# A change to a kernel

A Trainium2 kernel in raw Bass. Each change is traced through the code before it is run; then its result is given, and at the end why.

## The inputs

From the reference program:

~~~python
kernel_name = 'mk_seq_postln_d1_jaxref_r8_38e36b'
~~~

The reference program's inputs, by name, type and shape:

~~~text
L0_attn_x: float32 [32, 256, 128]
L0_attn_in_proj_w: float32 [512, 128]
L0_attn_in_proj_b: float32 [512]
L0_attn_conv_w: float32 [256, 1, 4]
L0_attn_conv_b: float32 [256]
L0_attn_A_log: float32 [256, 16]
L0_attn_B_param: float32 [256, 16]
L0_attn_C_param: float32 [256, 16]
L0_attn_log_dt: float32 [256]
L0_attn_out_proj_w: float32 [128, 256]
L0_attn_out_proj_b: float32 [128]
L0_ffn_shared_w1: float32 [256, 128]
L0_ffn_shared_w2: float32 [128, 256]
L0_ffn_expert_w1: float32 [8, 256, 128]
L0_ffn_expert_w2: float32 [8, 128, 256]
L0_ffn_router_w: float32 [8, 128]
L0_ffn_ln_gamma: float32 [128]
L0_ffn_ln_beta: float32 [128]
~~~

## The kernel

This version passes the check below. Parts that the changes do not touch are left out, as marked.

~~~python
from contextlib import ExitStack
import concourse.bass as bass
from concourse import mybir
F32 = mybir.dt.float32
I32 = mybir.dt.int32
ALU = mybir.AluOpType
ACT = mybir.ActivationFunctionType
AX = mybir.AxisListType
P = 128
BATCH, SEQ, DM = 32, 256, 128
TOK = BATCH * SEQ
DI = 256
NH = DI // P
NST = 16
L = 32
CH = SEQ // L
NC = BATCH * CH
NI = 32
TAPS = 4
BLK = 512
NBLK = TOK // BLK
BB = BLK // SEQ
CB = BLK // L
TB = BLK // P
NT = TOK // P
NE = 8
FF = 256
FH = FF // P
# ... lines 29 to 37 stand in the diff
READY = tuple(t - NE + 1 if t < NT else NPOS for t in R_TILE[1:])
FIRST = (0, *READY[:-1])
PAGES = 72
# ... lines 41 to 55 stand in the diff
            return ctx.enter_context(nc.sbuf_tensor(name, shape, dt))
        def sem(name):
            return ctx.enter_context(nc.semaphore(name))
        banks = ctx.enter_context(nc.psum_tensor("bank", [P, 4096], F32))
        bank = [banks[:, 512 * n:512 * (n + 1)] for n in range(8)]
        u_reg = sb("u_reg", [P, NH * NI * NC])
        t_reg = sb("t_reg", [P, NT * ROW])
        e_reg = sb("e_reg", [P, NH * NI * P])
        o_reg = sb("o_reg", [P, NH * NI * P])
        work = sb("work", [P, 7200])
        u_all = u_reg[:, :].rearrange("p (a h g i c) -> p a h g i c", a=HALVES, h=NH, i=NI, c=2)
        toep = t_reg[:, 0:NH * NI * P].rearrange("p (h i m) -> p h i m", h=NH, i=NI)
        enter = e_reg[:, :].rearrange("p (h i m) -> p h i m", h=NH, i=NI)
        leave = o_reg[:, :].rearrange("p (h i m) -> p h i m", h=NH, i=NI)
# ... lines 70 to 80 left out
        gate = [[work[:, 1024 + 512 * (2 * r + h):1536 + 512 * (2 * r + h)] for h in range(NH)] for r in range(2)]
        yT = [[work[:, 3072 + 512 * (2 * r + h):3584 + 512 * (2 * r + h)] for h in range(NH)] for r in range(3)]
        late = sb("late", [P, 2048])
# ... lines 84 to 105 left out
        pages_at = sb("pages_at", [P, PAGES], I32)
        ident = sb("ident", [P, P])
        decay = sb("decay", [P, NI])
        first_mask = sb("first_mask", [P, BATCH, CH])
        stats = [sb(f"stats{r}", [P, TB, 6]) for r in range(2)]
        mv = sb("mv", [P, NT, 2])
# ... lines 112 to 119 stand in the diff
        w_tap3 = logits[:, 0:4, :].rearrange("p e t -> p (e t)")
        slot = sb("slot", [P, NT], I32)
        weights_at = sb("weights_at", [P, PAGES], I32)
        sc = u_reg
        dt_ = sc[:, 0:2]
        a_ = sc[:, 8:40].rearrange("p (h n) -> p h n", h=NH)
        db = sc[:, 40:72].rearrange("p (h n) -> p h n", h=NH)
        wk = sc[:, 72:104].rearrange("p (h n) -> p h n", h=NH)
        aexp = sc[:, 104:136].rearrange("p (h n) -> p h n", h=NH)
        t_rev = sc[:, 136:168]
        t_fwd = sc[:, 168:200]
        pw_r = sc[:, 256:1280].rearrange("p (h n t) -> p h n t", h=NH, n=NST)
        pw_f = sc[:, 1280:2304].rearrange("p (h n t) -> p h n t", h=NH, n=NST)
        pw = sc[:, 256:2304]
# ... lines 134 to 146 stand in the diff
        w1T = u_reg[:, 0:GW]
        w2T = u_reg[:, GW:2 * GW]
        scales = sb("scales", [P, 96])
        WR = [FH * (1 + NE), 1 + NE]
        WD = [DM, FF]
        scale = [scales[:, 0:18], scales[:, 18:27]]
        above = [scales[:, 32:50], scales[:, 50:59]]
        below = [scales[:, 64:82], scales[:, 82:91]]
        WC = 5
# ... lines 156 to 177 left out
        rel, before, inside = part(288, 8), part(296, 8), part(304, 8)
# ... lines 179 to 182 left out
        wide8 = late[:, 512:512 + NE * MAXT].rearrange("p (e t) -> p e t", e=NE)
        lead = {n: late[:, at:at + NE * n] for n, at in ((24, 704), (20, 896))}
        e8, qv, lead2 = late[:, 1120:1128], late[:, 1128:1129], late[:, 1136:1152]
        tri = late[:, 1792:1920]
        ones = late[:, 1920:2048]
# ... lines 188 to 206 stand in the diff
        @block.sync
        def _(sp):
            for dst, src in ((logdt, log_dt), (alog, a_log), (bpar, b_par), (cpar, c_par), (w_nat, in_w_nat)):
                sp.dma_start(dst, src).then_inc(S["params_in"], 16)
            for k in range(NBLK):
# ... lines 212 to 217 stand in the diff
            for k in range(NBLK):
                if k < 2:
                    sp.wait_ge(S["a_mm"], NBLK - 1 + k)
                else:
                    sp.wait_ge(S["c_x2"], k - 1)
# ... lines 223 to 231 stand in the diff
                    n2 = nat[1].rearrange("p (e f) -> p e f", f=FF)
                    sp.dma_start(n1[:, 0, :, :], sw1.rearrange("(h p) d -> p h d", p=P)).then_inc(S["w_in1"], 16)
                    for e in range(NE):
                        sp.dma_start(n1[:, 1 + e, :, :], ew1[e].rearrange("(h p) d -> p h d", p=P)).then_inc(S["w_in1"], 16)
                    sp.wait_ge(S["b_y"], W_AT)
# ... lines 237 to 242 stand in the diff
                    if j % LOAD == 0 and j <= FIRST[b] < j + LOAD:
                        sp.wait_ge(S["r_dve"], r_at(b, 28))
                    if j == FIRST[b]:
                        sp.wait_ge(S[f"scat{b}"], 16 * TB * ROUTE[b])
                if j % LOAD == 0:
                    sp.load(page_regs, pages_at[0:1, j:j + LOAD])
                at = sp.snap(page_regs[j % LOAD], min_val=0, max_val=PAGES - 1)
                if j >= ZS:
                    sp.wait_ge(S["d_t"], (j - ZS) // LOAD + 1)
                if j >= ZN:
                    sp.wait_ge(S["d_f"], j - ZN + 1)
# ... lines 254 to 259 stand in the diff
        def _(pe):
            mm = nc.tensor.matmul
            pe.wait_ge(S["params_in"], 16 * NPAR)
            pe.wait_ge(S["w3_s"], NH)
            pe.wait_ge(S["consts"], 8)
            for h in range(NH):
                last = nc.tensor.transpose(bank[7][:, h * P:(h + 1) * P], w_nat[:, h, :], ident[:, :])
            last.then_inc(S["w3_t"], 1)
            for k in range(NBLK):
# ... lines 269 to 272 left out
                for h in range(NH):
                    mm(bank[2 * (k % 2) + h][:, :], w_in[:, h * P:(h + 1) * P], xT_sb[k % 2],
                       start=True, stop=True).then_inc(S["a_x1"], 1)
                if k == 0:
                    pe.wait_ge(S["w3_c"], 1)
                for h in range(NH):
# ... lines 279 to 287 stand in the diff
                if not peel:
                    pe.wait_ge(S["b_h"], i - 1)
                for h in range(NH):
                    last = mm(halved(bank[4 + r]), enter[:, h, bass.ds(i, 1), :].rearrange("p a m -> p (a m)"),
                              u_all[:, :, h, :, i, :],
                              start=(h == 0), stop=(h == NH - 1))
                last.then_inc(S["b_s"], 1)
            def outputs(i, r, peel, then):
# ... lines 296 to 303 left out
                for h in range(NH):
                    ov = bank[2 * r + h][:, 0:NC].rearrange("p (b c) -> p b c", c=CH)
                    last = mm(ov[:, :, 1:CH], leave[:, h, bass.ds(i, 1), :].rearrange("p a m -> p (a m)"),
# ... lines 307 to 330 left out
            def x2(k):
# ... lines 332 to 336 left out
                for h in range(NH):
                    last = mm(bank[h][:, :], w_in[:, DI + h * P:DI + (h + 1) * P], xT_sb[k % 2], start=True, stop=True)
                last.then_inc(S["c_x2"], 1)
            def out_tile(k, j):
                at = 1024 + 1024 * (k % 2) + 512 * (j // 2) + XW * (j % 2)
                return banks[:, at:at + XW]
            def project(k):
                pe.wait_ge(S["c_xb"], k + 1)
                if k == 0:
                    pe.wait_ge(S["params_late"], 16 * 5)
                    pe.wait_ge(S["g_ext"], 2)
# ... lines 348 to 355 stand in the diff
                    for h in range(NH):
                        last = mm(out_tile(k, j), yT[k % 3][h][:, cols], w_ext[:, h, :], start=False, stop=(h == NH - 1))
                last.then_inc(S["c_out"], 1)
            def count(b):
                pe.wait_ge(S["r_dve"], r_at(b, 5))
# ... lines 361 to 370 left out
            def turn_w(g):
# ... lines 372 to 375 left out
                for m in range(4):
                    last = nc.tensor.transpose(bank[7][:, m * P:(m + 1) * P], tern_block(4 * g + m)[0], ident[:, :])
# ... lines 378 to 391 left out
            def turn(g):
                if g >= 2:
                    pe.wait_ge(S["d_h"], g - 1)
                for j in range(LOAD * g, min(LOAD * (g + 1), NPOS)):
                    pe.wait_ge(S[f"d_in{j % ZS}"], 16 * (j // ZS + 1))
                    last = nc.tensor.transpose(bank[g % 2][:, j % LOAD * P:(j % LOAD + 1) * P], zs[j % ZN][:, 0:DM], ident[:, :])
                last.then_inc(S["d_t"], 1)
            def up(j):
                g, m = divmod(j, LOAD)
                pe.wait_ge(S["d_h"], g + 1)
                if j >= 3:
                    pe.wait_ge(S["d_act"], j - 2)
# ... lines 404 to 412 stand in the diff
                pe.wait_ge(S["d_act"], j + 1)
                if D_PREV[j] >= 0:
                    pe.wait_ge(S["d_f"], D_PREV[j] + 1)
                if D_BANK[j] == 6:
                    pe.wait_ge(S["r_dve"], r_at(NB - 1, 28))
                for h in range(FH):
                    mm(bank[D_BANK[j]][:, 0:DM], hs[j % 4][:, h * P:(h + 1) * P], w2T[:, h * P:(h + 1) * P],
# ... lines 420 to 426 stand in the diff
            turn(0)
            pe.wait_ge(S["c_z"], NT)
            pe.wait_ge(S["c_lg"], NBLK)
            for j in range(NPOS + 2):
                if j < NPOS:
                    up(j)
                if j % LOAD == 0 and j // LOAD + 1 < NG:
# ... lines 434 to 441 left out
        def _(act):
            af = nc.scalar.activation
# ... lines 444 to 450 left out
            def evac(k):
# ... lines 452 to 454 left out
                for h in range(NH):
                    act.wait_ge(S["a_x1"], NH * k + h + 1)
                    af(x1p[k % 2][h][:, :, TAPS - 1:], bank[2 * (k % 2) + h][:, :].rearrange("p (b t) -> p b t", b=BB),
                       ACT.Identity, bias=in_b_sb[:, h:h + 1]).then_inc(S["a_evac"], 1)
            def first_tap(k, h):
                act.wait_ge(S["a_evac"], NH * k + h + 1)
                if k:
                    act.wait_ge(S["a_add"], NH * (k - 1) + h + 1)
                af(tmp[h].rearrange("p (b t) -> p b t", b=BB), x1p[k % 2][h][:, :, 0:SEQ], ACT.Copy,
                   scale=conv_w_sb[:, h, 0:1]).then_inc(S["a_tmp"], 1)
            act.wait_ge(S["consts"], 8)
            act.wait_ge(S["tb_dve"], 7)
            act.wait_ge(S["w3_t"], 1)
            af(w_tap3, bank[7][:, 0:DI], ACT.Copy).then_inc(S["w3_c"], 1)
# ... lines 469 to 484 stand in the diff
                for h in range(NH):
                    act.wait_ge(S["a_add"], NH * k + h + 1)
                    af(acc[k % 3][h], acc[k % 3][h], ACT.Silu, bias=tap_bias[:, h:h + 1]).then_inc(S["a_silu"], 1)
# ... lines 488 to 501 stand in the diff
                    af(u_all[:, :, h, :, bass.ds(i, 1), :].rearrange("p a g x c -> p a g (x c)"), halved(bank[2 * r + h]),
                       ACT.Copy).then_inc(S["b_evac"], 1)
            with act.Fori(0, NI // 2) as j:
                b_evac(j * 2, 0)
                b_evac(j * 2 + 1, 1)
# ... lines 507 to 514 stand in the diff
                for h in range(NH):
                    af(gate[k % 2][h], bank[h][:, :], ACT.Silu, bias=in_b_sb[:, 2 + h:3 + h]).then_inc(S["c_gate"], 1)
            def add_out_bias(k):
                act.wait_ge(S[f"cT_in{k % 2}"], 16 * (k // 2 + 1))
                if k >= 3:
                    act.wait_ge(S["c_out"], k - 2)
                af(xb[k % 3], xT_sb[k % 2], ACT.Identity, bias=outb).then_inc(S["c_xb"], 1)
            def out_tile(k, j):
                at = 1024 + 1024 * (k % 2) + 512 * (j // 2) + XW * (j % 2)
                return banks[:, at:at + DM]
            def normalise(k):
# ... lines 526 to 529 left out
                for j in range(TB):
                    t = TB * k + j
                    af(z_rows[:, t, 0:DM], out_tile(k, j), ACT.Identity, bias=nb[:, t:t + 1],
                       scale=kk[:, t:t + 1]).then_inc(S["c_z"], 1)
# ... lines 534 to 567 left out
            def keep_h(g):
                act.wait_ge(S["d_t"], g + 1)
                if g >= 2:
                    act.wait_ge(S["d_up"], min(LOAD * (g - 1), NPOS))
                else:
                    act.wait_ge(S["c_ytr"], NH * NBLK)
                cols = slice(0, P * min(LOAD, NPOS - LOAD * g))
                af(hb[g % 2][:, cols], bank[g % 2][:, cols], ACT.Identity, bias=bet, scale=gam).then_inc(S["d_h"], 1)
            def hidden(j):
                act.wait_ge(S["d_up"], j + 1)
                if j >= 4:
# ... lines 579 to 590 stand in the diff
                    hidden(j)
                    if j % LOAD == 0 and j // LOAD + 1 < NG:
                        keep_h(j // LOAD + 1)
                if j == 1:
                    exponentials(NB - 1)
                if j >= LAG:
                    finish(j - LAG)
        @block.vector
        def _(dve):
            v = nc.vector
            n_tb = [0]
            def table(ins):
                ins.then_inc(S["tb_dve"], 1)
                n_tb[0] += 1
# ... lines 605 to 637 left out
            def conv(k):
# ... lines 639 to 641 left out
                for n, tap in enumerate((2, 1)):
                    for h in range(NH):
# ... lines 644 to 648 left out
                        prev = bank[4 + 2 * (k % 2) + h][:, :].rearrange("p (b t) -> p b t", b=BB) if n == 0 else av
                        v.scalar_tensor_tensor(out=av, in0=x1p[k % 2][h][:, :, tap:tap + SEQ],
                                               scalar=conv_w_sb[:, h, tap:tap + 1], in1=prev, op0=ALU.mult,
                                               op1=ALU.add).then_inc(S["a_conv"], 1)
            conv(0)
            settled()
# ... lines 655 to 665 stand in the diff
                dve.wait_ge(S["tb_zero_dve"], 2)
                for h in range(NH):
                    for q in range(4):
                        rows = slice(32 * q, 32 * q + 32)
                        v.tensor_copy(enter[rows, h, :, 32 * q + 16 * h:32 * q + 16 * h + 16],
                                      etr[rows, h, :, :].rearrange("p n i -> p i n")).then_inc(S["tb_place_dve"], 1)
            def spread(k):
# ... lines 673 to 679 stand in the diff
            for k in range(NBLK):
                if k + 1 < NBLK:
                    conv(k + 1)
# ... lines 683 to 685 left out
            def scan(i, r, peel):
                dve.wait_ge(S["b_s"], i + 1)
                dve.wait_ge(S["b_d0"], i + 1)
                if not peel:
                    dve.wait_ge(S["b_y"], i - 1)
                v.tensor_tensor_scan(states[r], decay_row[r], bank[4 + r][:, 0:NC], 0.0, ALU.mult,
                                     ALU.add).then_inc(S["b_h"], 1)
            scan(0, 0, True)
# ... lines 694 to 701 stand in the diff
            n_w = [0]
            def w_step(make):
                if n_w[0]:
# ... lines 705 to 707 left out
            def w_scale(n, c):
                cols, rows = chunk(n, c)
# ... lines 710 to 717 left out
            def w_compare(n, c, low):
                cols, rows = chunk(n, c)
# ... lines 720 to 731 left out
            for i in range(12, NI):
# ... lines 733 to 743 left out
                if i >= W_AT:
                    for n in range(2 * (i - W_AT), 2 * (i - W_AT) + 2):
                        stage, c = divmod(n, WC)
# ... lines 747 to 750 left out
                        elif stage == 3 or stage == 4:
                            w_compare(1, c, stage == 4)
            def gather(k, h):
                if k >= 3:
                    dve.wait_ge(S["c_out"], k - 2)
                v.transpose(yT[k % 3][h].rearrange("p (g c t) -> p g c t", c=2, t=L),
                            u_all[:, k // HB, h, CB // 2 * (k % HB):CB // 2 * (k % HB + 1), :, :].rearrange("p g i c -> p g c i"))\
                    .then_inc(S["c_ytr"], 1)
# ... lines 759 to 765 stand in the diff
            n_r = [0]
            def r(ins):
                ins.then_inc(S["r_dve"], 1)
                n_r[0] += 1
# ... lines 770 to 801 left out
            def place_rows(b, s):
                t0, t1 = R_TILE[b], R_TILE[b + 1]
                n = t1 - t0
                hot, run, at = (route_rows(m, b) for m in range(3))
# ... lines 806 to 859 left out
            def queue_pages(b, s):
# ... lines 861 to 873 left out
                elif s == 26:
                    r(v.tensor_tensor(queue, queue, both, ALU.add))
                    if final:
                        dve.wait_ge(S["r_dve"], n_r[0])
                        r(v.tensor_tensor(queue[:, 0:1], queue[:, 0:1], unused_q, ALU.add))
                elif s == 27:
                    r(v.tensor_scalar(diag[:, 0, :], ident[:, :], queue[:, 0:1], None, ALU.mult))
                    r(v.tensor_scalar(diag[:, 1, :], ident[:, :], queue[:, 1:2], None, ALU.mult))
                elif s == 28:
# ... lines 883 to 889 stand in the diff
                    first_choice(b, s)
                elif s <= 22:
                    place_rows(b, s)
                else:
                    queue_pages(b, s)
                assert n_r[0] == r_at(b, s), (b, s, n_r[0])
# ... lines 896 to 919 left out
            def shift_and_logits(k):
                dve.wait_ge(S["c_k"], k + 1)
                cols = slice(TB * k, TB * (k + 1))
                for n in range(2):
                    t = TB * k + 2 * n
                    ins = v.tensor_tensor(logits[:, :, t:t + 2].rearrange("p e t -> p t e"), out_pair(k, n)[:, :, DM:XW],
# ... lines 926 to 943 left out
            for k in range(NBLK):
# ... lines 945 to 948 left out
                if k + 3 < NBLK:
                    gather(k + 3, 0)
                beside(k, 10)
                if k + 3 < NBLK:
# ... lines 953 to 970 stand in the diff
                if j >= FR:
                    dve.wait_ge(S["d_y"], j - FR + 1)
                v.scalar_tensor_tensor(out=fb[j % FR], in0=zs[j % ZN][:, 0:DM], scalar=zs[j % ZN][:, DM + 2:DM + 3],
                                       in1=bank[D_BANK[j]][:, 0:DM], op0=ALU.mult, op1=ALU.add).then_inc(S["d_f1"], 1)
            def add_routed(j):
                g, m = divmod(j, LOAD)
                dve.wait_ge(S["d_f1"], j + 1)
                v.scalar_tensor_tensor(out=fb[j % FR], in0=bank[D_BANK[j]][:, DM:2 * DM],
                                       scalar=zs[j % ZN][:, DM + 1:DM + 2], in1=fb[j % FR], op0=ALU.mult,
# ... lines 980 to 1010 stand in the diff
                in_between(j, 0)
                if j >= 1:
                    row_stats(j - 1)
                in_between(j, 1)
                if j < NPOS:
                    add_routed(j)
                in_between(j, 2)
# ... lines 1018 to 1031 stand in the diff
            g.memset(work[:, 1024:3096], 0.0).then_inc(S["consts"], 1)
            g.iota(t_rev, pattern=[[-1, L]], base=L - 1, channel_multiplier=0,
                   allow_small_or_imprecise_dtypes=True).then_inc(S["consts"], 1)
            g.iota(t_fwd, pattern=[[1, L]], base=1, channel_multiplier=0,
                   allow_small_or_imprecise_dtypes=True).then_inc(S["consts"], 1)
            g.memset(ident[:, :], 0.0).then_inc(S["consts"], 1)
            g.memset(first_mask[:, :, :], 1.0).then_inc(S["consts"], 1)
            g.memset(half_neg[:, :], -0.5).then_inc(S["consts"], 1)
            g.memset(half_pos[:, :], 0.5)
            pool.wait_ge(S["consts"], 6)
            g.memset(first_mask[:, :, 0:1], 0.0).then_inc(S["consts"], 1)
            g.affine_select(out=ident[:, :], in_=ident[:, :], compare_op=ALU.not_equal, fill=1.0, base=0,
# ... lines 1044 to 1055 stand in the diff
                    pool.wait_ge(S["a_conv"], 4 * k + 2 + h + 1)
                    g.tensor_tensor(acc[k % 3][h], acc[k % 3][h], tmp[h], ALU.add).then_inc(S["a_add"], 1)
                if k < 2:
# ... lines 1059 to 1069 stand in the diff
                g.tensor_tensor(decay_row[r], first_mask[:, :, :].rearrange("p b c -> p (b c)"),
                                decay[:, bass.ds(i, 1)].broadcast_to([P, NC]), ALU.mult).then_inc(S["b_d0"], 1)
            pool.wait_ge(S["a_tr"], NH * NBLK)
            pool.wait_ge(S["consts"], 8)
# ... lines 1074 to 1104 left out
            def w_subtract(m):
                n, c = divmod(m, WC)
                cols, rows = chunk(n, c)
                pool.wait_ge(S["w_q"], W_LOW[n] + c + 1)
                g.tensor_tensor(tern[n][:, cols], tern[n][:, cols], nat[n][:, cols], ALU.subtract)\
                    .then_inc(S["w_sub"], 1)
            for i in range(26, NI):
                multipliers(i, i % 2, False)
                w_subtract(i - 26)
# ... lines 1114 to 1123 stand in the diff
            def widths(b):
                pool.wait_ge(S["r_dve"], r_at(b, 2))
# ... lines 1126 to 1133 stand in the diff
            def sort_rows(b, first, last):
                if first == 0:
                    pool.wait_ge(S["r_dve"], r_at(b, 22))
                    pool.wait_ge(S["r_sinv"], b + 1)
                    pool.wait_ge(S["c_z"], R_TILE[b + 1])
                    pool.wait_ge(S["r_cst"], 13)
                for t in range(R_TILE[b] + first, R_TILE[b] + last):
                    g.indirect_dma_start(sorted_rows, bass.IndirectOffsetOnAxis(ap=slot[:, t:t + 1], axis=0),
# ... lines 1142 to 1190 stand in the diff
def kernel(**inputs):
    import numpy as np
    import concourse.bacc as bacc
    from concourse.bass_utils import run_bass_kernel_spmd as run
    a = {k: np.asarray(v) for k, v in inputs.items()}
    rows = np.ascontiguousarray(a["L0_attn_x"].reshape(TOK, DM))
# ... lines 1197 to 1216 left out
~~~

## The check

Each version is built for the chip and then run in the instruction-level simulator with its race detector on. The run must end, and the outputs must be finite and agree with the reference within bounds. A version can fail by a data race, a semaphore race, a deadlock, NaN or inf, wrong values, a read of memory that it has not written, or a refusal by the build. The simulator fills memory that was never written with NaN and refuses most reads of bytes that still belong to an earlier tile. The race detector takes semaphore waits and drains, with what follows from them, as order. Queue order serves between TensorE's matmuls and transposes, except in the row-tile case below; on another engine it does not order a compute instruction's write after an earlier compute instruction's read, whatever the distance. It also counts as data races, when nothing orders them, two engines on one PSUM bank and 32-partition quadrant, reads included; two matmuls from different row tiles of one tiling mode into one bank and quadrant; and two Pool instructions in which different Q7 cores both read or both write the same 16 partitions, the cores being counted from each operand's start partition. A wait on an engine's compute instruction covers its earlier compute instructions. Most reads of SBUF or PSUM bytes last written under another tensor's name are refused, padding included.

## Change 1, to the kernel above

~~~diff
--- before.py
+++ after.py
@@ -29,9 +29,9 @@
 ROW = DM + 3
 HALVES = 2
 HB = NBLK // HALVES
-ROUTE = (6, 5, 5)
+ROUTE = (5, 5, 6)
 NB = len(ROUTE)
-R_BLK = (0, 6, 11, 16)
+R_BLK = (0, 5, 10, 16)
 R_TILE = tuple(TB * k for k in R_BLK)
 MAXT = TB * max(ROUTE)
 NPOS = NT + NE - 1
@@ -41,15 +41,19 @@
 EPS = 1e-5
 LOAD = 4
 NG = (NPOS + LOAD - 1) // LOAD
-ZN = 32
+ZN = 48
 ZS = 8
+WS = 8
 YR = 24
-FR = 12
+FR = 20
+ROOTS = (0, 8, 16, 24, 32, 40, 48, 56, 64, 68, NPOS)
+NR = len(ROOTS) - 1
 XW = DM + NE
 FILL = PAGES // 4
 def build(nc, xT, in_wT, in_w_nat, in_b, conv_w, conv_b, a_log, b_par, c_par, log_dt, out_wT, out_w_nat, out_b,
           sw1, sw2, ew1, ew2, routerT, gamma, beta, out):
     sorted_rows = nc.dram_tensor("sorted_rows", (PAGES * P, ROW), F32).ap()
+    expert_w = nc.dram_tensor("expert_w", (NE * P, 2 * FF), F32).ap().rearrange("(e p) f -> p e f", p=P)
     sorted_slots = sorted_rows.rearrange("(j p) w -> p j w", p=P)
     with ExitStack() as ctx:
         def sb(name, shape, dt=F32):
@@ -112,8 +116,9 @@
         var_a = [sb(f"var_a{r}", [P, TB]) for r in range(2)]
         kk = sb("kk", [P, NT])
         nb = sb("nb", [P, NT])
-        mv_d = [sb(f"mv_d{r}", [P, LOAD, 2]) for r in range(4)]
-        norm = [sb(f"norm{r}", [P, 3, LOAD]) for r in range(4)]
+        mv_d = [late[:, 1152 + 16 * r:1168 + 16 * r].rearrange("p (m s) -> p m s", s=2) for r in range(3)]
+        norm = [late[:, 1200 + 40 * r:1240 + 40 * r].rearrange("p (i m) -> p i m", i=5) for r in range(3)]
+        stats_d = late[:, 1320:1344].rearrange("p (m s) -> p m s", m=LOAD)
         half_neg = sb("half_neg", [P, TB])
         half_pos = sb("half_pos", [P, MAXT])
         logits = sb("logits", [P, NE, NT])
@@ -134,13 +139,13 @@
         esrc = sc[:, 2304:3328].rearrange("p (h n t) -> p h n t", h=NH, n=NST)
         ksrc = sc[:, 3328:4352].rearrange("p (h n t) -> p h n t", h=NH, n=NST)
         kpad = sc[:, 4352:4480].rearrange("p (h t) -> p h t", h=NH)
-        windows = [bass.AP(sc[:, :].tensor, 4352 + 64 * h, [[NH * NI * NC, P], [1, L], [1, L]]) for h in range(NH)]
+        windows = [bass.AP(sc[:, :].tensor, 4352 + 64 * h + L - 1, [[NH * NI * NC, P], [-1, L], [1, L]]) for h in range(NH)]
         osrc = sc[:, 4480:6528].rearrange("p (h t s) -> p h t s", h=NH, s=32)
         dsrc = sc[:, 6528:6560]
         w_nat = sc[:, 11328:11584].rearrange("p (h m) -> p h m", h=NH)
-        ttr = sc[:, 8256:10304].rearrange("p (h t i) -> p h t i", h=NH, i=NI)
+        ttr = sc[:, 8256:10304].rearrange("p (h i t) -> p h i t", h=NH, i=NI)
         etr = sc[:, 10304:11328].rearrange("p (h n i) -> p h n i", h=NH, i=NI)
-        otr = late[:, :].rearrange("p (h t i) -> p h t i", h=NH, i=NI)
+        otr = late[:, :].rearrange("p (h i t) -> p h i t", h=NH, i=NI)
         GW = (1 + NE) * FF
         nat = [work[:, 4700:4700 + GW], t_reg[:, 0:GW]]
         tern = [e_reg[:, 4096:4096 + GW], o_reg[:, 4096:4096 + GW]]
@@ -188,19 +193,20 @@
         zs = [e_reg[:, ROW * r:ROW * (r + 1)] for r in range(ZN)]
         hb = [u_reg[:, 8192 + 512 * r:8704 + 512 * r] for r in range(2)]
         hs = [u_reg[:, 9216 + 512 * r:9728 + 512 * r] for r in range(4)]
-        ws = [u_reg[:, 11264 + 512 * r:11776 + 512 * r].rearrange("p (m f) -> p m f", m=2) for r in range(4)]
+        ws = [u_reg[:, (11264 if r < 4 else FF - 4 * 512) + 512 * r:][:, 0:512].rearrange("p (m f) -> p m f", m=2)
+              for r in range(WS)]
         yt = [u_reg[:, 13312 + 128 * r:13440 + 128 * r] for r in range(YR)]
         fb = [u_reg[:, 4608 + 128 * r:4736 + 128 * r] for r in range(FR)]
         fill = work[:, 2048:2048 + FILL * ROW].rearrange("p (j w) -> p j w", w=ROW)
         S = {n: sem(n) for n in (
-            "params_in", "params_late", "consts", "tb_act", "tb_dve", "w3_s", "w3_t", "w3_c", "a_tmp", "a_add", "tb_zero", "tb_zero_dve", "tb_place_act", "tb_place_dve", "tb_place_pool",
+            "params_in", "params_late", "consts", "tb_act", "tb_dve", "w3_s", "w3_t", "w3_c", "a_tmp", "a_add", "tb_zero", "tb_zero_dve", "tb_place_toep", "tb_place_dve", "tb_place_leave",
             "xT_in0", "xT_in1", "a_x1", "a_mm", "a_evac", "a_conv", "a_silu", "a_tr",
             "b_s", "b_y", "b_h", "b_d0", "b_evac", "g_in", "g_cen", "g_x", "g_mm", "g_ext",
-            "cT_in0", "cT_in1", "c_x2", "c_gate", "c_ytr", "c_mul_p", "c_mul_v", "c_xb", "c_out",
+            "cT_in0", "cT_in1", "c_x2", "c_gate", "c_ytr", "c_mul", "c_xb", "c_out",
             "c_st", "c_ag", "c_u", "c_k", "c_nb", "c_lg", "c_z",
             "r_dve", "r_exp", "r_pe", "r_cst", "r_sinv", "fill_in", "unused", *(f"scat{b}" for b in range(NB)),
             "w_in1", "w_in2", "w_q", "w_sub", "w_s", "w_t", "w_c",
-            *(f"d_in{r}" for r in range(ZS)), "d_t", "d_h", "d_w", "d_up", "d_act", "d_o", "d_f1", "d_f", "d_st", "d_ag", "d_u", "d_rs", "d_nb", "d_y",
+            *(f"d_in{r}" for r in range(ZS)), "d_t", "d_h", "w_out", *(f"d_w{r}" for r in range(WS)), "d_up", "d_act", "d_o", "d_f1", "d_f", "d_st", "d_ag", "d_rt", "d_nb", "d_y",
             *(f"d_sc{m}" for m in range(YR)))}
         NPAR = 9
         block = ctx.enter_context(nc.Block())
@@ -212,6 +218,17 @@
                 if k >= 2:
                     sp.wait_ge(S["a_mm"], k - 1)
                 sp.dma_start(xT_sb[k % 2], xT[:, k * BLK:(k + 1) * BLK]).then_inc(S[f"xT_in{k % 2}"], 16)
+                for n in range(2 * (k - 3), 2 * (k - 2)) if 3 <= k < 7 else (k + 1,) if 7 <= k < 15 else ():
+                    h, q = divmod(n % 8, 4)
+                    rows = slice(32 * q, 32 * q + 32)
+                    if n == 0:
+                        sp.wait_ge(S["tb_dve"], TB_TR)
+                    if n < 8:
+                        sp.wait_ge(S["tb_zero"], 3 if h == 0 else 4)
+                        sp.dma_start(toep[rows, h, :, 32 * q:32 * q + 32], ttr[rows, h, :, :]).then_inc(S["tb_place_toep"], 16)
+                    else:
+                        sp.wait_ge(S["tb_zero"], 6)
+                        sp.dma_start(leave[rows, h, :, 32 * q:32 * q + 32], otr[rows, h, :, :]).then_inc(S["tb_place_leave"], 16)
                 if k == 1:
                     for dst, src in ((w_ext[:, :, 0:DM], out_wT), (w_rt[:, :], routerT), (gam, gamma), (bet, beta), (outb, out_b)):
                         sp.dma_start(dst, src).then_inc(S["params_late"], 16)
@@ -223,9 +240,13 @@
                     sp.wait_ge(S["c_xb"], k - 1)
                 sp.dma_start(xT_sb[k % 2], xT[:, k * BLK:(k + 1) * BLK]).then_inc(S[f"cT_in{k % 2}"], 16)
                 if k == 0:
-                    sp.wait_ge(S["tb_place_act"], 16 - O_POOL)
-                    sp.wait_ge(S["tb_place_pool"], O_POOL)
+                    sp.wait_ge(S["tb_place_leave"], 16 * 8)
                     sp.dma_start(w_o_nat, out_w_nat).then_inc(S["g_in"], 16)
+                if k in (13, 15):
+                    m = (k - 13) // 2
+                    sp.wait_ge(S["w_c"], 5 if m == 0 else 9)
+                    sp.dma_start(expert_w[:, :, FF * m:FF * (m + 1)], (w1T, w2T)[m][:, FF:].rearrange("p (e f) -> p e f", f=FF))\
+                        .then_inc(S["w_out"], 16)
                 if k == 1:
                     sp.wait_ge(S["a_tr"], NH * NBLK)
                     n1 = nat[0].rearrange("p (e h d) -> p e h d", h=FH, d=DM)
@@ -237,6 +258,17 @@
                     sp.dma_start(n2[:, 0, :], sw2).then_inc(S["w_in2"], 16)
                     sp.dma_start(n2[:, 1:, :], ew2.rearrange("e d f -> d e f")).then_inc(S["w_in2"], 16)
             page_regs = [sp.alloc_register(f"page{n}") for n in range(LOAD)]
+            expert_regs = [sp.alloc_register(f"expert{n}") for n in range(LOAD)]
+            def fetch(j):
+                if j == 0:
+                    sp.wait_ge(S["w_out"], 16 * 2)
+                if j % LOAD == 0:
+                    sp.load(expert_regs, weights_at[0:1, j:j + LOAD])
+                at = sp.snap(expert_regs[j % LOAD], min_val=0, max_val=NE - 1)
+                if j >= WS:
+                    sp.wait_ge(S["d_o"], j - WS + 1)
+                sp.dma_start(ws[j % WS].rearrange("p (a m) f -> p a (m f)", a=1), expert_w[:, bass.ds(at, 1), :])\
+                    .then_inc(S[f"d_w{j % WS}"], 16)
             sp.wait_ge(S["w_t"], 9)
             for j in range(NPOS):
                 for b in range(NB):
@@ -254,6 +286,10 @@
                     sp.wait_ge(S[f"d_sc{(j - ZN) % YR}"], 16 * ((j - ZN) // YR + 1))
                 sp.dma_start(zs[j % ZN].rearrange("p (a w) -> p a w", a=1), sorted_slots[:, bass.ds(at, 1), :])\
                     .then_inc(S[f"d_in{j % ZS}"], 16)
+                if j >= AHEAD:
+                    fetch(j - AHEAD)
+            for j in range(NPOS - AHEAD, NPOS):
+                fetch(j)
             for m in range(YR):
                 sp.wait_ge(S[f"d_sc{m}"], 16 * len(range(m, NPOS, YR)))
         @block.tensor
@@ -279,9 +315,9 @@
                     last = mm(bank[4 + 2 * (k % 2) + h][:, :], w_tap3[:, h * P:(h + 1) * P], xT_sb[k % 2],
                               start=True, stop=True)
                 last.then_inc(S["a_mm"], 1)
-            pe.wait_ge(S["tb_place_act"], 16 - O_POOL)
+            pe.wait_ge(S["tb_place_toep"], 16 * 8)
             pe.wait_ge(S["tb_place_dve"], 8)
-            pe.wait_ge(S["tb_place_pool"], O_POOL)
+            pe.wait_ge(S["tb_place_leave"], 16 * 8)
             pe.wait_ge(S["a_tr"], NH * NBLK)
             pe.wait_ge(S["a_evac"], NH * NBLK)
             def chunk_states(i, r, peel):
@@ -348,8 +384,7 @@
                 if k >= 2:
                     pe.wait_ge(S["c_z"], TB * (k - 1))
                     pe.wait_ge(S["c_lg"], k - 1)
-                pe.wait_ge(S["c_mul_p"], k + 1)
-                pe.wait_ge(S["c_mul_v"], k + 1)
+                pe.wait_ge(S["c_mul"], k + 1)
                 for j in range(TB):
                     cols = slice(j * P, (j + 1) * P)
                     mm(out_tile(k, j), xb[k % 3][:, cols], x_ext[:, :], start=True, stop=False)
@@ -404,9 +439,9 @@
                 moving = hb[g % 2][:, m * P:(m + 1) * P]
                 for h in range(FH):
                     mm(bank[2 + j % 3][:, h * P:(h + 1) * P], w1T[:, h * P:(h + 1) * P], moving, start=True, stop=True)
-                pe.wait_ge(S["d_w"], j + 1)
+                pe.wait_ge(S[f"d_w{j % WS}"], 16 * (j // WS + 1))
                 for h in range(FH):
-                    last = mm(bank[2 + j % 3][:, FF + h * P:FF + (h + 1) * P], ws[j % 4][:, 0, h * P:(h + 1) * P], moving,
+                    last = mm(bank[2 + j % 3][:, FF + h * P:FF + (h + 1) * P], ws[j % WS][:, 0, h * P:(h + 1) * P], moving,
                               start=True, stop=True)
                 last.then_inc(S["d_up"], 1)
             def down(j):
@@ -420,7 +455,7 @@
                        start=(h == 0), stop=(h == FH - 1))
                 for h in range(FH):
                     last = mm(bank[D_BANK[j]][:, DM:2 * DM], hs[j % 4][:, FF + h * P:FF + (h + 1) * P],
-                              ws[j % 4][:, 1, h * P:(h + 1) * P], start=(h == 0), stop=(h == FH - 1))
+                              ws[j % WS][:, 1, h * P:(h + 1) * P], start=(h == 0), stop=(h == FH - 1))
                 last.then_inc(S["d_o"], 1)
             pe.wait_ge(S["w_c"], 9)
             pe.wait_ge(S["c_gate"], NH * NBLK)
@@ -469,16 +504,6 @@
             evac(0)
             for h in range(NH):
                 first_tap(0, h)
-            def place(n):
-                h, q = divmod(n % 8, 4)
-                rows = slice(32 * q, 32 * q + 32)
-                if n < 8:
-                    af(toep[rows, h, :, 32 * q:32 * q + 32],
-                       ttr[rows, h, :, :].rearrange("p t i -> p i t")[:, :, ::-1],
-                       ACT.Copy).then_inc(S["tb_place_act"], 1)
-                else:
-                    af(leave[rows, h, :, 32 * q:32 * q + 32], otr[rows, h, :, :].rearrange("p t i -> p i t"),
-                       ACT.Copy).then_inc(S["tb_place_act"], 1)
             for k in range(NBLK):
                 if k + 1 < NBLK:
                     evac(k + 1)
@@ -488,14 +513,6 @@
                 if k + 1 < NBLK:
                     for h in range(NH):
                         first_tap(k + 1, h)
-                if 1 <= k <= 4:
-                    act.wait_ge(S["tb_zero"], 3 if k <= 2 else 4)
-                    act.wait_ge(S["tb_dve"], TB_TR)
-                    place(2 * k - 2)
-                    place(2 * k - 1)
-                elif 5 <= k < 5 + 8 - O_POOL:
-                    act.wait_ge(S["tb_zero"], 6)
-                    place(8 + O_POOL + k - 5)
             def b_evac(i, r):
                 act.wait_ge(S["b_y"], i + 1)
                 for h in range(NH):
@@ -507,8 +524,7 @@
             def gates(k):
                 act.wait_ge(S["c_x2"], k + 1)
                 if k >= 2:
-                    act.wait_ge(S["c_mul_p"], k - 1)
-                    act.wait_ge(S["c_mul_v"], k - 1)
+                    act.wait_ge(S["c_mul"], k - 1)
                 elif k == 0:
                     act.wait_ge(S["b_y"], NI)
                     act.wait_ge(S["fill_in"], 16 * (PAGES // FILL))
@@ -579,12 +595,13 @@
                     act.wait_ge(S["d_o"], j - 3)
                 af(hs[j % 4], bank[2 + j % 3][:, :], ACT.Silu).then_inc(S["d_act"], 1)
             def finish(j):
-                g, m = divmod(j, LOAD)
-                act.wait_ge(S["d_nb"], g + 1)
+                n = max(i for i in range(NR) if ROOTS[i] <= j)
+                m = j - ROOTS[n]
+                act.wait_ge(S["d_nb"], n + 1)
                 if j >= YR:
                     act.wait_ge(S[f"d_sc{j % YR}"], 16 * (j // YR))
-                af(yt[j % YR], fb[j % FR], ACT.Identity, bias=norm[g % 4][:, 2, m:m + 1],
-                   scale=norm[g % 4][:, 1, m:m + 1]).then_inc(S["d_y"], 1)
+                af(yt[j % YR], fb[j % FR], ACT.Identity, bias=norm[n % 3][:, 4, m:m + 1],
+                   scale=norm[n % 3][:, 2, m:m + 1]).then_inc(S["d_y"], 1)
             keep_h(0)
             for j in range(NPOS + LAG):
                 if j < NPOS:
@@ -655,11 +672,11 @@
             for h in range(NH):
                 table(v.tensor_reduce(kpad[:, h, 0:L], ksrc[:, h, :, :].rearrange("p n t -> p t n"), AX.X, ALU.add))
                 table(v.transpose(etr[:, h, :, :].rearrange("p n i -> p (n i)"), esrc[:, h, :, :].rearrange("p n t -> p (n t)")))
-                table(v.transpose(otr[:, h, :, :].rearrange("p t i -> p (t i)"), osrc[:, h, :, :].rearrange("p t s -> p (t s)")))
+                table(v.transpose(otr[:, h, :, :].rearrange("p i t -> p t i"), osrc[:, h, :, :]))
             table(v.transpose(decay[:, :], dsrc))
             settled()
             for h in range(NH):
-                table(v.transpose(ttr[:, h, :, :], windows[h]))
+                table(v.transpose(ttr[:, h, :, :].rearrange("p i t -> p t i"), windows[h]))
             assert n_tb[0] == TB_TR, n_tb[0]
             settled()
             def place_enter():
@@ -673,7 +690,7 @@
                 dve.wait_ge(S["a_silu"], NH * (k + 1))
                 if k == HB:
                     dve.wait_ge(S["tb_place_dve"], 8)
-                    dve.wait_ge(S["tb_place_act"], 8)
+                    dve.wait_ge(S["tb_place_toep"], 16 * 8)
                 for h in range(NH):
                     v.transpose(u_all[:, k // HB, h, CB // 2 * (k % HB):CB // 2 * (k % HB + 1), :, :].rearrange("p g i c -> p g c i"),
                                 acc[k % 3][h].rearrange("p (g c t) -> p g c t", c=2, t=L)).then_inc(S["a_tr"], 1)
@@ -694,8 +711,7 @@
             scan(1, 1, True)
             dve.wait_ge(S["params_late"], 16 * 5)
             v.tensor_scalar(w_g[:, :], w_rt[:, :], gam, None, ALU.mult).then_inc(S["g_cen"], 1)
-            dve.wait_ge(S["tb_place_act"], 16 - O_POOL)
-            dve.wait_ge(S["tb_place_pool"], O_POOL)
+            dve.wait_ge(S["tb_place_leave"], 16 * 8)
             v.tensor_scalar(center, ident[:, :], 1.0 / DM, None, ALU.subtract).then_inc(S["g_cen"], 1)
             v.tensor_copy(beta_cols, bet.broadcast_to([P, P])).then_inc(S["g_cen"], 1)
             v.tensor_copy(x_ext[:, 0:DM], ident[:, :]).then_inc(S["g_x"], 1)
@@ -759,7 +775,8 @@
             def gate_mul(k):
                 dve.wait_ge(S["c_gate"], NH * (k + 1))
                 dve.wait_ge(S["c_ytr"], NH * (k + 1))
-                v.tensor_tensor(yT[k % 3][1], yT[k % 3][1], gate[k % 2][1], ALU.mult).then_inc(S["c_mul_v"], 1)
+                rows, gates = (ap[:, at:at + NH * BLK] for ap, at in ((work, 3072 + NH * BLK * (k % 3)), (work, 1024 + NH * BLK * (k % 2))))
+                v.tensor_tensor(rows, rows, gates, ALU.mult).then_inc(S["c_mul"], 1)
             def out_pair(k, n):
                 at = 1024 + 1024 * (k % 2) + 512 * n
                 return banks[:, at:at + 2 * XW].rearrange("p (j w) -> p j w", w=XW)
@@ -883,7 +900,7 @@
                     dve.wait_ge(S["r_pe"], 2 * b + 2)
                     q = slice(FIRST[b], PAGES if final else READY[b])
                     r(v.tensor_scalar(pages_at[:, q], bank[6][:, q], float(P), None, ALU.mult))
-                    r(v.tensor_scalar(weights_at[:, q], bank[6][:, P + q.start:P + q.stop], float(P * FF), None, ALU.mult))
+                    r(v.tensor_scalar(weights_at[:, q], bank[6][:, P + q.start:P + q.stop], float(P), None, ALU.mult))
             def route(b, s):
                 dve.wait_ge(S["r_dve"], n_r[0])
                 if s <= 5:
@@ -953,18 +970,6 @@
                     gather(k + 3, 1)
                 beside(k, 11)
                 shift_and_logits(k)
-            at_regs = [dve.alloc_register(f"weights_at{n}") for n in range(LOAD)]
-            def fetch(j):
-                if j % LOAD == 0:
-                    for b in range(NB):
-                        if j <= FIRST[b] < j + LOAD:
-                            dve.wait_ge(S["r_dve"], r_at(b, 28))
-                    dve.load(at_regs, weights_at[0:1, j:j + LOAD])
-                at = dve.snap(at_regs[j % LOAD], min_val=0, max_val=(NE - 1) * FF)
-                if j >= 4:
-                    dve.wait_ge(S["d_o"], j - 3)
-                routed = u_reg[:, FF:FF + 2 * GW].rearrange("p (m x) -> p m x", m=2)
-                v.tensor_copy(ws[j % 4], routed[:, :, bass.ds(at, FF)]).then_inc(S["d_w"], 1)
             def add_shared(j):
                 g, m = divmod(j, LOAD)
                 dve.wait_ge(S["d_o"], j + 1)
@@ -980,31 +985,51 @@
                                        op1=ALU.add).then_inc(S["d_f"], 1)
             def row_stats(j):
                 dve.wait_ge(S["d_f"], j + 1)
-                v.bn_stats(stats[j // LOAD % 2][:, j % LOAD, :], fb[j % FR]).then_inc(S["d_st"], 1)
+                if j >= LOAD:
+                    dve.wait_ge(S["d_ag"], j - LOAD + 1)
+                v.bn_stats(stats_d[:, j % LOAD, :], fb[j % FR]).then_inc(S["d_st"], 1)
             def row_moments(j):
-                g, m = divmod(j, LOAD)
+                n = max(i for i in range(NR) if ROOTS[i] <= j)
+                if n >= 3 and j == ROOTS[n]:
+                    dve.wait_ge(S["d_y"], ROOTS[n - 2])
                 dve.wait_ge(S["d_st"], j + 1)
-                v.bn_aggr(mv_d[g % 4][:, m, :], stats[g % 2][:, m, :]).then_inc(S["d_ag"], 1)
-            def variances(g):
-                if g >= 4:
-                    dve.wait_ge(S["d_y"], LOAD * (g - 3))
-                dve.wait_ge(S["d_ag"], min(LOAD * (g + 1), NPOS))
-                v.tensor_scalar(norm[g % 4][:, 0, :], mv_d[g % 4][:, :, 1], EPS, None, ALU.add).then_inc(S["d_u"], 1)
-            def shifts(g):
-                dve.wait_ge(S["d_rs"], g + 1)
-                v.scalar_tensor_tensor(out=norm[g % 4][:, 2, :], in0=mv_d[g % 4][:, :, 0], scalar=-1.0,
-                                       in1=norm[g % 4][:, 1, :], op0=ALU.mult, op1=ALU.mult).then_inc(S["d_nb"], 1)
-            dve.wait_ge(S["w_c"], 9)
-            for j in range(4):
-                fetch(j)
+                v.bn_aggr(mv_d[n % 3][:, j - ROOTS[n], :], stats_d[:, j % LOAD, :]).then_inc(S["d_ag"], 1)
+            def row_root(n, step):
+                size = ROOTS[n + 1] - ROOTS[n]
+                x, h, y, t, shift = (norm[n % 3][:, i, 0:size] for i in range(5))
+                if step == 0:
+                    dve.wait_ge(S["d_ag"], ROOTS[n + 1])
+                else:
+                    dve.wait_ge(S["d_rt"], RT_STEPS * n + step)
+                if step == 0:
+                    ins = v.tensor_scalar(x, mv_d[n % 3][:, 0:size, 1], EPS, None, ALU.add)
+                elif step == 1:
+                    ins = v.tensor_scalar(h.bitcast(I32), x.bitcast(I32), 1, None, ALU.arith_shift_right)
+                elif step == 2:
+                    ins = v.tensor_scalar(y.bitcast(I32), h.bitcast(I32), -1.0, float(0x5f3759df), ALU.mult, ALU.add)
+                elif step < RT_STEPS and step % 3 == 0:
+                    ins = v.tensor_tensor(h, x, y, ALU.mult)
+                elif step < RT_STEPS and step % 3 == 1:
+                    ins = v.scalar_tensor_tensor(out=t, in0=h, scalar=-0.5, in1=y, op0=ALU.mult, op1=ALU.mult)
+                elif step < RT_STEPS:
+                    ins = v.scalar_tensor_tensor(out=y, in0=t, scalar=1.5, in1=y, op0=ALU.add, op1=ALU.mult)
+                if step < RT_STEPS:
+                    ins.then_inc(S["d_rt"], 1)
+                else:
+                    v.scalar_tensor_tensor(out=shift, in0=mv_d[n % 3][:, 0:size, 0], scalar=-1.0, in1=y, op0=ALU.mult,
+                                           op1=ALU.mult).then_inc(S["d_nb"], 1)
             for stage in range(6):
                 route(NB - 1, stage)
             def in_between(j, m):
-                stage = 6 + 5 * j + m
+                stage = 6 + 4 * j + m
                 if stage <= 27:
                     route(NB - 1, stage)
                 elif j == 9 and m == 2:
                     route(NB - 1, 28)
+                for n in range(NR - 2):
+                    step = 4 * (j - ROOTS[n + 1]) + m - 3
+                    if 0 <= step <= RT_STEPS:
+                        row_root(n, step)
             for j in range(NPOS + 1):
                 if j < NPOS:
                     add_shared(j)
@@ -1018,14 +1043,9 @@
                 if j >= 1:
                     row_moments(j - 1)
                 in_between(j, 3)
-                if j % LOAD == 2 and j > LOAD:
-                    shifts(j // LOAD - 1)
-                if j + 4 < NPOS:
-                    fetch(j + 4)
-                in_between(j, 4)
-                if j and (j % LOAD == 0 or j == NPOS):
-                    variances((j - 1) // LOAD)
-            shifts(NG - 1)
+            for n in range(NR - 2, NR):
+                for step in range(RT_STEPS + 1):
+                    row_root(n, step)
         @block.gpsimd
         def _(pool):
             g = nc.gpsimd
@@ -1044,12 +1064,6 @@
                             pattern=[[-1, P]], channel_multiplier=1).then_inc(S["consts"], 1)
             for ap in (kpad, osrc):
                 g.memset(ap, 0.0).then_inc(S["tb_zero"], 1)
-            def place(n):
-                h, q = divmod(n, 4)
-                rows = slice(32 * q, 32 * q + 32)
-                g.tensor_copy(leave[rows, h, :, 32 * q:32 * q + 32],
-                              otr[rows, h, :, :].rearrange("p t i -> p i t")).then_inc(S["tb_place_pool"], 1)
-                pool.wait_ge(S["tb_place_pool"], n + 1)
             for k in range(NBLK):
                 for h in range(NH):
                     pool.wait_ge(S["a_tmp"], NH * k + h + 1)
@@ -1059,11 +1073,6 @@
                     g.memset(toep[:, k, :, :], 0.0).then_inc(S["tb_zero"], 1)
                 elif k < 4:
                     g.memset(leave[:, k - 2, :, :], 0.0).then_inc(S["tb_zero"], 1)
-                if k % 3 == 2 and 1 <= k // 3 <= O_POOL:
-                    pool.wait_ge(S["tb_zero"], 6)
-                    pool.wait_ge(S["tb_dve"], TB_TR)
-                    pool.wait_ge(S["a_add"], NH * (k + 1))
-                    place(k // 3 - 1)
             def multipliers(i, r, peel):
                 if not peel:
                     pool.wait_ge(S["b_h"], i - 1)
@@ -1114,10 +1123,6 @@
             for m in range(NI - 26, 2 * WC):
                 w_subtract(m)
             pool.wait_ge(S["fill_in"], 16 * (PAGES // FILL))
-            def multiply(k):
-                pool.wait_ge(S["c_gate"], NH * (k + 1))
-                pool.wait_ge(S["c_ytr"], NH * (k + 1))
-                g.tensor_tensor(yT[k % 3][0], yT[k % 3][0], gate[k % 2][0], ALU.mult).then_inc(S["c_mul_p"], 1)
             def root(k):
                 pool.wait_ge(S["c_u"], k + 1)
                 g.tensor_tensor(kk[:, TB * k:TB * (k + 1)], var_a[k % 2][:, :], half_neg[:, :], ALU.pow).then_inc(S["c_k"], 1)
@@ -1126,8 +1131,6 @@
                 n = TB * ROUTE[b]
                 g.tensor_tensor(z_rows[:, R_TILE[b]:R_TILE[b + 1], DM + 2], ratio[:, 0:n], half_pos[:, 0:n],
                                 ALU.pow).then_inc(S["r_sinv"], 1)
-            multiply(0)
-            multiply(1)
             pool.wait_ge(S["w_sub"], 2 * WC)
             g.iota(z_rows[:, :, DM:DM + 1].bitcast(I32).rearrange("p t a -> p (t a)"), pattern=[[P, NT]], base=0,
                    channel_multiplier=1).then_inc(S["r_cst"], 1)
@@ -1142,49 +1145,36 @@
                                          z_rows[:, t, :], None).then_inc(S[f"scat{b}"], 16)
             for k in range(NBLK):
                 root(k)
-                if k + 2 < NBLK:
-                    multiply(k + 2)
                 for b in range(NB - 1):
                     if k == R_BLK[b + 1]:
                         widths(b)
-                if k >= NBLK - 8:
-                    sort_rows(0, 3 * (k - NBLK + 8), 3 * (k - NBLK + 9))
+                if 7 <= k < 13:
+                    sort_rows(0, 3 * (k - 7), 3 * (k - 6))
+                elif k == 13:
+                    sort_rows(0, 18, 20)
+                    sort_rows(1, 0, 1)
+                elif k > 13:
+                    sort_rows(1, 3 * k - 41, 3 * k - 38)
             def scatter(j):
                 pool.wait_ge(S["d_y"], j + 1)
                 g.indirect_dma_start(out, bass.IndirectOffsetOnAxis(ap=zs[j % ZN][:, DM:DM + 1].bitcast(I32), axis=0),
                                      yt[j % YR], None).then_inc(S[f"d_sc{j % YR}"], 16)
-            def row_root(n):
-                pool.wait_ge(S["d_u"], n + 1)
-                g.tensor_tensor(norm[n % 4][:, 1, :], norm[n % 4][:, 0, :], half_neg[:, :], ALU.pow).then_inc(S["d_rs"], 1)
-            sort_rows(1, 0, 13)
-            row_root(0)
-            sort_rows(1, 13, 20)
-            row_root(1)
+            sort_rows(1, 7, 20)
             widths(2)
-            row_root(2)
-            sort_rows(2, 0, 5)
-            sent, done = 0, 5
-            for n in range(3, NG + 1):
-                for j in range(sent, D_SENT[n]):
-                    scatter(j)
-                sent = D_SENT[n]
-                if n < NG:
-                    row_root(n)
-                if done < 20:
-                    more = min(done + 4, 20)
-                    sort_rows(2, done, more)
-                    done = more
+            sort_rows(2, 0, 24)
+            for j in range(NPOS):
+                scatter(j)
 TB_TR = 21
-O_POOL = 2
 R_STEPS = (2, 2, 2, 2, 1, 1, 1, 2, 3, 1, 1, 1, 1, 1, 1, 2, 2, 2, 2, 2, 2, 3, 3, 1, 2, 3, 1, 2, 2)
 def r_at(b, s):
     more = (s >= 25) + (s >= 26) if b == NB - 1 else 0
     return 2 + b * sum(R_STEPS) + sum(R_STEPS[:s + 1]) + more
 D_BANK = [(5, 7)[j % 2] if j < 10 else 5 + j % 3 for j in range(NPOS)]
 D_PREV = [max((i for i in range(j) if D_BANK[i] == D_BANK[j]), default=-1) for j in range(NPOS)]
-D_SENT = [0, 0, 0, 2, 4, 6, 8, 11, 17, 23, 29, 35, 41, 47, 52, 56, 60, 64, NPOS]
+RT_STEPS = 12
+AHEAD = 4
 TURN_AT = 5
-LAG = 9
+LAG = 14
 G_AT = 12
 W_AT = 18
 W_LOW = (8 + 5, 8 + 5 + 5 + 8 + 5)
~~~

### Trace

1. Hunks in order.
 - Constants: `ROUTE=(5,5,6)`, so `R_TILE=(0,20,40,64)` and `FIRST=(0,13,33)`. `ZN` 48, `WS` 8, `FR` 20, new `ROOTS`, new DRAM `expert_w`.
 - `mv_d`, `norm`, `stats_d` move to `late` 1152..1344.
 - `windows` gets a negative step; `ttr` and `otr` become i-major.
 - `ws` has 8 slots; semaphores are renamed.
 - SP: DMAs place `toep` and `leave`, dump `expert_w`, and `fetch` expert weights.
 - PE: waits renamed, `ws[j % WS]`.
 - ACT: `place` removed, `c_mul`, new `finish`.
 - DVE: transposes, one 1024-column `gate_mul`, `weights_at` scale P, `fetch` removed, Newton `row_root`.
 - Pool: `place`, `multiply`, `row_root` removed; sorting and scattering rescheduled. Tail constants: `RT_STEPS=12`, `AHEAD=4`, `LAG=14`.

2. Space and overlays. `zs` ends at 48*131 = 6288 of 8192 columns and overlays `tern[0]` (4096..6400). SP waits `w_t` 9 before the first `zs` load, so the weight transposes are done. `fb` ends at 4608+2560 = 7168, below `hb` at 8192. `ws[4..7]` lie at 256, 768, 1280 and 1792, ending at 2304: the routed part of `w1T`. `fetch(0)` waits `w_out` 32, so both dumps are complete, and `up` reads `w1T` only in 0..256. Closed.

3. Table layout. Old `toep[p,i,m]` was `ttr[p,31-m,i]`, a transpose of window row 31-m. The new window starts at offset L-1 and steps -1, so its row m is old row 31-m; offsets run 0..62 inside the 64-wide `kpad`. `otr` is only stored in another order. Values match.

4. Placement DMAs. k=3..6 give n=0..7; k=7..14 give n=8..15, eight of each kind. `tb_zero` 3 counts `kpad`, `osrc`, `toep[0]`; 4 adds `toep[1]`; 6 adds both halves of `leave`. Could SP block the x loads these need? At k=3 it waits for tables that follow `conv(0)`; at k=7 it waits for Pool's k=3, whose x is already issued. Consumers wait for all 128, the full count the Trainium skill's DMA page asks for. `spread(8)`, which overwrites `ttr`, waits 128 too. Closed.

5. Dumps. 18 blocks per matrix at four per group make `w_c` 5 cover `w1T` and 9 cover both. The k=13 and k=15 waits come after that trip's x DMA; k=15 holds back no x load. The place that issues `turn_w` is left out, so the k=13 wait is not fully closed.

6. `fetch` on SP. `fetch(j)` follows zs j+4. zs 4g+7 needs `fetch(4g+2)`, thus `down(4g-6)`, already issued when PE reaches `turn(g+1)`. At FIRST 13 and 33 SP waits for scatters that need routing and `c_z`. Route 28 is at DVE j=9, and `down(10)` is the first user of bank 6. `weights_at` 32..35 is read after the wait at j=32. No cycle appears in these lines; PE's own routing trips are left out.

7. Root chain. Step s of group n waits `d_rt >= 12n+s`, and twelve steps increment. For groups 0 to 7 step 0 falls at j=ROOTS[n+1], m=3, after `row_moments(j-1)`; step 12 falls three trips later. `finish(ROOTS[n])` runs at ACT trip ROOTS[n]+14, while DVE needs only +11. Group n reuses ring slot n%3 after `d_y >= ROOTS[n-2]`; for n=9 that is 56, reached at ACT trip 69, after `hidden(69)`. The `stats_d` reuse waits `d_ag >= j-3`. The fp32 integer seed rounds by about a hundred ulps, which three Newton steps erase. Closed.

8. `gate_mul`. Rows 3072+1024*(k%3) are exactly `yT[k%3][0..1]`; gates 1024+1024*(k%2) are both gate halves. Both tensors are in SBUF at partition 0. One `c_mul` per k serves PE (k+1) and ACT (k-1). Closed.

9. The removed `multiply(0)` and `multiply(1)` carried waits. The old Pool order was: `wait fill_in`; `wait_ge(S["c_gate"], NH * (k + 1))`; then `w_sub`; then `g.iota(z_rows[:, :, DM:DM + 1]...)`. ACT's `gates(0)` waits `b_y >= NI`, so `c_gate` told Pool that PE had ended all `outputs(i)`. Now only `fill_in` and `w_sub` stand before the iota. Does the iota touch bytes PE still reads?

10. The `z_rows` definition is left out, but `t_reg` is sized `NT * ROW` = 8384, exactly 64 rows of 131, and no other shown region fits. `toep = t_reg[:, 0:NH * NI * P]` is the same tensor. The iota writes column 131t+128 for every t. Row t=30 gives 4058, inside `toep[:,0,31,:]` (3968..4095); t=61 gives 8119, inside `toep[:,1,31,:]` (8064..8191). These are operands of the last phase-b trip.

11. Can `w_sub` imply that the last trip is over? Pool's own subtraction 9 waits `w_q >= 31+4+1 = 36`. DVE makes the low compares of matrix 1 in stage 4, n=20..24, with n=24 at i=30. By then DVE has seen at most `b_y` 29 or 30 through `scan` ("wait b_y, i - 1"), since `scan(31)` itself waits only `b_y` 30. `outputs(31)` depends on `scan(31)`. Pool's `multipliers(31)` waits `b_h` 30, weaker still. None implies `b_y` 32.

12. Can `fill_in` imply it? SP's printed stream issues no fill, and ACT goes from the b-evacuation loop straight to `gates`. The fill must precede `gates(0)`; its issuing line is left out. Pool's left-out stretch comes before `multipliers(26)`, which feeds the later scans, so a wait for `b_y` 32 there would deadlock. If the fill is issued there, `fill_in` adds no order.

13. Step 11 shows the read is live: PE's last `outputs` can still be streaming `toep` when Pool writes index integers into it. The Trainium skill's overview says engines run in parallel unless a semaphore stands between them. The detector needs only the absence of order.

14. Other Pool pieces: sorting covers 0..20 of batch 0; batch 1 gets tile 0 at k=13, then 1..4 at k=14 and 4..7 at k=15, then 7..20; batch 2 gets 0..24. Counts are complete, and `sort_rows` waits `c_z` and `r_sinv`.

15. Weighing. Placement, fetch and root chains close on the printed waits, apart from the left-out positions named. The deleted multiplies took away Pool's only visible path from `b_y` 32 to the `z_rows` iota. That gives an unordered Pool write against PE reads of `toep`, at the start of phase c, ahead of any later numeric effect. The forecast is a data race.

Verdict before the run: it fails with a data race (chance of passing: 13 in 100).

### Result

The version failed with a data race.

~~~text
RaceCondition: Single-core race (core 0)
WRITE(t_reg) without proper synchronization with prior op READ(t_reg) which is PE instruction #253, but this WRITE is only synchronized with PE instructions through #250.
Prior Instruction I-1822 :  PE Matmult wait:S[b_evac]>=58 out=[dt.float32@bank_set:[[4096, 128], [1, 256]]] in=[dt.float32@u_reg_set+60:[[16384, 128], [8192, 2], [64, 64], [1, 2]], dt.float32@t_reg_set+3840:[[8384, 128], [1, 128]]] start_tensor_calc=True stop_tensor_calc=False tile_size=(128, 128) tile_position=(0, 0) 
Current Instruction I-6750 :  PL Iota wait:S[w_sub]>=10 out=[dt.int32@t_reg_set+128:[[8384, 128], [131, 64]]] pattern=[[128, 64]] base=0 channel_multiplier=1  update:S[r_cst]++1
~~~

## Trying a fix

Step 9, with steps 10, 11 and 13, already found it. The write is Pool's Iota, `t_reg_set+128` with step 131; the PE Matmult reads `t_reg_set+3840`, `toep` for i=30. Its only printed wait is `w_sub` 10. The repair must restore the waits deleted with `multiply(0)` and `multiply(1)`.

~~~diff
--- before.py
+++ after.py
@@ -1132,4 +1132,6 @@
                 g.tensor_tensor(z_rows[:, R_TILE[b]:R_TILE[b + 1], DM + 2], ratio[:, 0:n], half_pos[:, 0:n],
                                 ALU.pow).then_inc(S["r_sinv"], 1)
+            pool.wait_ge(S["c_gate"], NH * 2)
+            pool.wait_ge(S["c_ytr"], NH * 2)
             pool.wait_ge(S["w_sub"], 2 * WC)
             g.iota(z_rows[:, :, DM:DM + 1].bitcast(I32).rearrange("p t a -> p (t a)"), pattern=[[P, NT]], base=0,
~~~

`c_gate` 4 follows ACT's wait for `b_y` NI, so every `toep` read precedes the iota. `c_ytr` 4 restores the order behind DVE's first gathers. Pool waited for both counts at this place before the change, and `gate_mul` needs nothing from Pool, so a new deadlock is unlikely. The risk is a second fault hidden behind this one: the `w_c` 5 wait on SP at k=13, the new `late` overlays, or the fetch order, each resting partly on left-out lines. Chance of passing: 77 in 100.

The patched version passed the check.

The run confirms that the restored waits remove the race and cause no deadlock; the patched version was not run on a chip. It orders more than the iota needs: `c_gate` 2 already follows `b_y` NI, and neither `c_gate` 4 nor the `c_ytr` wait was tested alone. Pool gives up starting before `gates(1)` and the first gathers are done. So "must restore the waits" is too strict: for this race the repair need not bring back every deleted wait. The forecast names its left-out lines.

## Why change 1 failed

Two names for one tensor share bytes, so a write through `z_rows` needs a semaphore path from the last TensorE read through `toep`. Before the change, `multiply(0)` gave it: its `c_gate` wait followed ACT's `b_y >= NI`. A chip could be harmed: the Trainium skill's overview says engines run in parallel without a semaphore between them, and the write would change weights in use. Whether it lands in time there is not run.

The trace in hindsight. The forecast was right. Steps 9 to 11 decided it: the lost `c_gate` path to `b_y` 32, the overlay of iota columns on `toep`, and the weak reach of `w_sub`. Step 10 worked out i=31 (column 4058); the message names i=30, where row t=29 writes column 3927. Both lie in the same unprotected stretch.

One sentence of step 7 is too wide: step 0 of a group waits `d_ag`, not `d_rt`, and only the later steps wait `d_rt >= 12n+s`; this has no part in the fault.

Steps 10 and 12 rested on left-out lines: the `z_rows` definition, inferred from the 8384 columns, and the place that issues the fill. The message settles both doubts for this pair: it prints the iota on `t_reg` with step 131, and order only through #250. The doubts in steps 5 and 6 about unseen PE positions are settled only by the patched version passing.

To carry over. When a change deletes a block from an engine's stream, list the waits it carried and trace what each implied through other engines. Then check every later read and write of that engine, and of engines that wait on it, against other engines' accesses to the same bytes under any name.
